# A change to a kernel

A Trainium2 kernel in raw Bass. Each change is traced through the code before it is run; then its result is given, and at the end why.

## The inputs

From the reference program:

~~~python
kernel_name = 'mk_lm_tower_d1_tok_ids1024_r4_d7b0c0'
~~~

The reference program's inputs, by name, type and shape:

~~~text
x: int32 [16, 128]
L0_tok_head_emb: float32 [2500, 256]
L0_tok_head_w: float32 [256, 256]
L0_tok_tail_emb0: float32 [12500, 64]
L0_tok_tail_lin0: float32 [64, 256]
L0_tok_tail_emb1: float32 [32500, 64]
L0_tok_tail_lin1: float32 [64, 256]
L0_tok_tail_emb2: float32 [15000, 16]
L0_tok_tail_lin2: float32 [16, 256]
L0_attn_Wq: float32 [256, 256]
L0_attn_bq: float32 [256]
L0_attn_Wk: float32 [256, 256]
L0_attn_bk: float32 [256]
L0_attn_Wv: float32 [256, 256]
L0_attn_bv: float32 [256]
L0_ffn_w1: float32 [1024, 256]
L0_ffn_conv_w: float32 [1024, 1, 3]
L0_ffn_conv_b: float32 [1024]
L0_ffn_w2: float32 [256, 1024]
~~~

## The kernel

This version passes the check below. Parts that the changes do not touch are left out, as marked.

~~~python
from contextlib import ExitStack
import concourse.bass as bass
from concourse import mybir
ALU = mybir.AluOpType
ACT = mybir.ActivationFunctionType
AX = mybir.AxisListType
F32 = mybir.dt.float32
BF16 = mybir.dt.bfloat16
I32 = mybir.dt.int32
NB = 16
L = 128
D = 256
KC = D // 128
NH = 16
HD = D // NH
NG = 4
# ... lines 17 to 22 stand in the diff
WIDTHS = [256, 64, 64, 16]
COLS = [0, 256, 320, 384, 400]
EC = [128, 128, 128, 16]
NITER = 6
LN_EPS = 1e-5
RSQRT_BITS = float(0x5F3759DF - 0x80000000)
FAR = float(1 << 24)
MAGIC = 1.5 * 2.0 ** 23
def lm_tower(nc, tok, head_emb, tail_emb0, tail_emb1, tail_emb2, wcat, wq, wk, wv, bq, bk, bv,
             w1, w2, conv_w, conv_b, out):
    tables = [head_emb, tail_emb0, tail_emb1, tail_emb2]
    with ExitStack() as ctx:
        def sb(name, shape, dt=F32):
# ... lines 36 to 42 stand in the diff
            for n in shape[2:]:
# ... lines 44 to 67 left out
        w1_q = carve("B", [128, KC, HID], BF16)
        w2_q = carve("B", [128, HC, D], BF16)
        parity = sb("parity", [128, 2])
        tok_i = sb("tok_i", [128, NB], I32)
# ... lines 72 to 78 stand in the diff
        xhat = carve("A", [128, D])
        h_row = carve("A", [128, D])
        xT = carve("A", [128, KC, L])
        qT = carve("A", [128, KC, L])
        kT = carve("A", [128, KC, 2, L])
        nmax = sb("nmax", [128, NG, GH])
        rsum = sb("rsum", [128, NG, GH])
        rinv = sb("rinv", [128, NG, GH])
        stats = sb("stats", [128, 6])
# ... lines 88 to 97 stand in the diff
        colsums = sb("colsums", [128, NB * NG, GH])
# ... lines 99 to 114 stand in the diff
        rstd2 = sb("rstd2", [128, 4])
        amax = sb("amax", [128, 2])
        aclip = sb("aclip", [128, 2])
        ainv = sb("ainv", [128, 2])
# ... lines 119 to 132 stand in the diff
        one2 = ctx.enter_context(nc.psum_tensor("one2", [128, 512], F32))
# ... lines 134 to 140 left out
        emb_loaded = sem("emb_loaded")
# ... lines 142 to 146 left out
        idx_ready = sem("idx_ready")
# ... lines 148 to 159 left out
        qk_copied = sem("qk_copied")
        v_ready = sem("v_ready")
        v_copied = sem("v_copied")
        scores_ready = sem("scores_ready")
        max_ready = sem("max_ready")
        exp_ready = sem("exp_ready")
        rinv_ready = sem("rinv_ready")
        s_ready = sem("s_ready")
        st_ready = sem("st_ready")
# ... lines 169 to 175 stand in the diff
        wq_steps = sem("wq_steps")
# ... lines 177 to 179 left out
        e0_ready = sem("e0_ready")
        q_ready = sem("q_ready")
        q_copied = sem("q_copied")
# ... lines 183 to 190 stand in the diff
        a_ready = sem("a_ready")
# ... lines 192 to 196 left out
        conv_ready = sem("conv_ready")
        silu_ready = sem("silu_ready")
# ... lines 199 to 205 left out
        y_ready = sem("y_ready")
# ... lines 207 to 212 stand in the diff
        @block.sync
        def _(sp):
            sp.dma_start(tok_i[:, :], tok).then_inc(tok_loaded, 16)
            sp.dma_start(wcat_sb[:, 0:3, :], wcat[0:384, :].rearrange("(c p) n -> p c n", p=128)).then_inc(wa_loaded, 16)
            sp.dma_start(wcat_sb[0:16, 3, :], wcat[384:400, :]).then_inc(wa_loaded, 16)
            for dst, src in ((wq_sb, wq), (wk_sb, wk), (wv_sb, wv)):
                sp.dma_start(dst[:, :, :], src.rearrange("(c p) n -> p c n", p=128)).then_inc(wb_loaded, 16)
            sp.dma_start(bq_sb[:, :], bq).then_inc(wb_loaded, 16)
            sp.dma_start(bk_sb[:, :], bk).then_inc(wb_loaded, 16)
            sp.dma_start(bv_sb[:, :], bv.partition_broadcast(128)).then_inc(wb_loaded, 16)
            sp.dma_start(cw_sb[:, :, :], conv_w).then_inc(cw_loaded, 16)
            sp.dma_start(cb_sb[:, :], conv_b).then_inc(cw_loaded, 16)
            with sp.Fori(0, NB) as b:
                sp.wait_ge(h_copied, b + 1)
                sp.dma_start(h_dram[bass.ds(b, 1)].rearrange("a l d -> (a l) d"), h_row[:, :]).then_inc(h_stored, 16)
            sp.wait_ge(h_stored, 16 * NB)
            sp.wait_ge(v_copied, NB)
            sp.dma_start(w_f.rearrange("p (c n) -> p c n", c=KC), w1.rearrange("(c p) n -> p c n", p=128)).then_inc(w1_loaded, 16)
            sp.wait_ge(w_quantized, 1)
            sp.dma_start(w_f.rearrange("p (c n) -> p c n", c=HC), w2.rearrange("(c p) n -> p c n", p=128)).then_inc(w2_loaded, 16)
            def store(b):
                sp.wait_ge(y_copied, b + 1)
                sp.dma_start(out[bass.ds(b, 1)].rearrange("a l d -> (a l) d"), y_out[:, :]).then_inc(y_stored, 16)
            def load_h(b):
                sp.dma_start(h_in[:, :], h_dram[bass.ds(b, 1)].rearrange("a l d -> (a l) d")).then_inc(h_loaded, 16)
# ... lines 238 to 249 left out
        def _(pool):
            def prepare(b):
                if not (isinstance(b, int) and b == 0):
                    pool.wait_ge(embT_ready, b)
                nc.gpsimd.tensor_copy(idx_now[:, :], idx_all[:, bass.ds(b, 1), :].rearrange("p a t -> p (a t)")).then_inc(pool_steps, 1)
                nc.gpsimd.memset(emb[:, :], 0.0).then_inc(pool_steps, 1)
                pool.wait_ge(pool_steps, 2 * b + 2)
            def gather(b):
                for t in range(4):
                    nc.gpsimd.indirect_dma_start(
                        out=emb[:, COLS[t]:COLS[t + 1]], out_offset=None, in_=tables[t],
                        in_offset=bass.IndirectOffsetOnAxis(ap=idx_now[:, t:t + 1], axis=0),
                        bounds_check=CUTS[t + 1] - CUTS[t] - 1, oob_is_err=False).then_inc(emb_loaded, 16)
# ... lines 263 to 271 left out
            pool.wait_ge(idx_ready, 1)
# ... lines 273 to 294 stand in the diff
                pe.wait_ge(emb_loaded, 64 * (n + 1))
                if not (isinstance(n, int) and n == 0):
                    pe.wait_ge(v_copied, n)
                for c in range(4):
                    mm = pe.transpose(front[0:EC[c], c * L:(c + 1) * L], emb[:, c * 128:c * 128 + EC[c]], ident[:, :])
                mm.then_inc(embT_ready, 1)
            def front_h(n):
                pe.wait_ge(embT_copied, n + 1)
                for c in range(4):
                    mm = pe.matmul(front[:, 0:D], embT[0:EC[c], c, :], wcat_sb[0:EC[c], c, :], start=(c == 0), stop=(c == 3))
                mm.then_inc(h_ready, 1)
            def front_xT(n):
                pe.wait_ge(xhat_ready, n + 1)
                for c in range(KC):
                    mm = pe.transpose(front[:, c * L:(c + 1) * L], xhat[:, c * 128:(c + 1) * 128], ident[:, :])
                mm.then_inc(xT_ready, 1)
            def front_qk(n):
                pe.wait_ge(xT_copied, n + 1)
                for m, w in enumerate((wq_sb, wk_sb)):
                    for t in range(KC):
                        o = (m * KC + t) * L
                        for c in range(KC):
                            mm = pe.matmul(front[:, o:o + L], w[:, c, t * 128:(t + 1) * 128], xT[:, c, :],
                                           start=(c == 0), stop=(c == KC - 1))
                mm.then_inc(qk_ready, 1)
            def front_v(n):
                pe.wait_ge(qk_copied, n + 1)
# ... lines 322 to 332 stand in the diff
                                       kT[r, t, :, :].rearrange("p a l -> p (a l)"), start=True, stop=True)
                        if t == KC - 1:
# ... lines 335 to 354 stand in the diff
            pe.wait_ge(wa_loaded, 16 * N_WA)
            front_h(0)
            front_xT(0)
            pe.wait_ge(wb_loaded, 16 * N_WB)
# ... lines 359 to 389 stand in the diff
            pe.wait_ge(c_steps, 5)
            pe.matmul(one2[:, 128:129], ones[0:1, :], cone[0:1, 2:3], start=True, stop=True).then_inc(cb_ready, 1)
# ... lines 392 to 401 stand in the diff
                    mm = pe.matmul(bank[g][:, i * L:(i + 1) * L], E[:, g, i, :], E[:, g, i, :], start=True, stop=True)
                mm.then_inc(q_ready, 1)
            def p_step(b, it, g):
# ... lines 405 to 426 stand in the diff
                aT_ps = one2[:, 0:KC * L // 2].bitcast(BF16)
                for c in range(KC):
                    mm = pe.transpose(aT_ps[:, c * L:(c + 1) * L], a_q[:, c * 128:(c + 1) * 128], ident_b[:, :])
                mm.then_inc(aT_ready, 1)
                pe.matmul(one1[:, 256:256 + L], ones[:, :], diag[:, 0, :], start=True, stop=True).then_inc(g1_ready, 1)
            def ff_hidden(f):
                pe.wait_ge(aT_copied, f + 1)
                for c in range(HC):
                    for k in range(KC):
                        mm = pe.matmul(pair1[:, c // 4, (c % 4) * L:(c % 4 + 1) * L], w1_q[:, k, c * 128:(c + 1) * 128],
                                       aT[:, k, :], start=(k == 0), stop=(k == KC - 1))
                mm.then_inc(hid_ready, 1)
            def ff_max(f):
                pe.wait_ge(pmax_ready, f + 1)
                pe.transpose(one2[:, 0:128], pmax[:, :], ident[:, :]).then_inc(pmaxT_ready, 1)
            def ff_rows(f):
                pe.wait_ge(s2_ready, f + 1)
                pe.matmul(one2[:, 128:128 + L], ones[:, :], diag[:, 1, :], start=True, stop=True).then_inc(s2row_ready, 1)
            def ff_out(f):
                pe.wait_ge(act_q_ready, f + 1)
                for c in range(HC):
                    mm = pe.matmul(one2[:, 256:512], act_q[:, c, :], w2_q[:, c, :], start=(c == 0), stop=(c == HC - 1))
                mm.then_inc(y_ready, 1)
            def weight_sum(k):
                pe.wait_ge(wq_steps, 5 * k + 1)
# ... lines 452 to 483 stand in the diff
            ff_rows(NB - 1)
            ff_out(NB - 1)
        @block.scalar
        def _(sc):
            def embT_copy(n):
                sc.wait_ge(embT_ready, n + 1)
                sc.activation(embT[:, 0:3, :], front[:, 0:3 * L].rearrange("p (c l) -> p c l", c=3), ACT.Copy)
                sc.activation(embT[0:16, 3, :], front[0:16, 3 * L:4 * L], ACT.Copy).then_inc(embT_copied, 1)
            def xT_copy(n):
                sc.wait_ge(xT_ready, n + 1)
                sc.activation(xT[:, :, :], front[:, 0:KC * L].rearrange("p (c l) -> p c l", c=KC), ACT.Copy).then_inc(xT_copied, 1)
            def exps(b, j):
                sc.wait_ge(max_ready, NG * b + j + 1)
                for i in range(GH):
                    ins = sc.activation(S[:, j, i, :], bank[j][:, i * L:(i + 1) * L], ACT.Exp, bias=nmax[:, j, i:i + 1],
                                        accum_out=rsum[:, j, i:i + 1])
# ... lines 500 to 528 stand in the diff
                    pass
                sc.activation(Q[:, g, :, :], bank[g][:, :].rearrange("p (i l) -> p i l", i=GH), ACT.Copy).then_inc(q_copied, 1)
# ... lines 531 to 572 stand in the diff
            dve.wait_ge(tok_loaded, 16)
            dve.tensor_copy(tok_f[:, :], tok_i[:, :]).then_inc(idx_steps, 1)
            dve.wait_ge(idx_steps, 1)
            dve.tensor_scalar(rel_f[:, 0, :], tok_f[:, :], 0.0, None, ALU.max)
            for t in range(1, 4):
                ins = dve.tensor_scalar(rel_f[:, t, :], tok_f[:, :], float(-CUTS[t]), None, ALU.add)
            ins.then_inc(idx_steps, 1)
            dve.wait_ge(idx_steps, 2)
# ... lines 581 to 587 stand in the diff
            dve.tensor_copy(ident_b[:, :], ident[:, :]).then_inc(const_steps, 1)
            dve.wait_ge(const_steps, 3)
            dve.tensor_scalar(parity[:, :], parity[:, :], 0.25, None, ALU.mult).then_inc(parity_ready, 1)
            dve.wait_ge(parity_ready, 1)
            LS = 11
            def rsqrt(var, r, steps, base):
                def then(ins, k):
                    ins.then_inc(steps, 1)
                    dve.wait_ge(steps, base + k)
                v, half, t, y = (r[:, k:k + 1] for k in range(4))
                then(dve.tensor_scalar(v, var, LN_EPS, None, ALU.add), 1)
                dve.tensor_scalar(half, v, 0.5, None, ALU.mult).then_inc(steps, 1)
                then(dve.tensor_scalar(y.bitcast(I32), v.bitcast(I32), -0.5, RSQRT_BITS, ALU.mult, ALU.add), 3)
# ... lines 601 to 613 stand in the diff
                dve.tensor_scalar(xhat[:, :], front[:, 0:D], mv[:, 0:1], rstd[:, 3:4], ALU.subtract, ALU.mult).then_inc(xhat_ready, 1)
            def qk_copy(n):
                dve.wait_ge(qk_ready, n + 1)
                if not (isinstance(n, int) and n == 0):
                    dve.wait_ge(scores_ready, NG * n)
                for t in range(KC):
                    dve.tensor_scalar(qT[:, t, :], front[:, t * L:(t + 1) * L], bq_sb[:, t:t + 1], None, ALU.add)
                for t in range(KC):
                    for a in range(2):
# ... lines 623 to 636 stand in the diff
                dve.tensor_reduce(nmax[:, j, :], bank[j][:, :].rearrange("p (i l) -> p i l", i=GH), AX.X, ALU.max, negate=True).then_inc(max_ready, 1)
            def recip(b, j):
                dve.wait_ge(exp_ready, NG * b + j + 1)
# ... lines 640 to 687 stand in the diff
            dve.tensor_copy(cmax[:, 1:2], cmax[:, 0:1]).then_inc(c_steps, 1)
            dve.wait_ge(ct_ready, 1)
            dve.tensor_reduce(cone[0:1, 0:1], one2[0:1, 0:128], AX.X, ALU.max).then_inc(c_steps, 1)
# ... lines 691 to 711 left out
            def weight_quant(k):
# ... lines 713 to 720 left out
                dve.tensor_scalar(w_f, w_f, -1.0, MAGIC, ALU.max, ALU.add).then_inc(wq_steps, 1)
                dve.wait_ge(wq_steps, 5 * k + 5)
                dve.tensor_scalar(dst, w_f, MAGIC, None, ALU.subtract).then_inc(w_quantized, 1)
            def w_step(b, it, g):
                dve.wait_ge(q_copied, NG * (NITER * b + it) + g + 1)
# ... lines 726 to 732 stand in the diff
                dve.wait_ge(h_loaded, 16 * (b + 1))
                if not (isinstance(b, int) and b == 0):
                    dve.wait_ge(y_copied, b)
                dve.tensor_tensor(h2[:, :], h_in[:, :], Y_all[:, bass.ds(b * D, D)], ALU.add).then_inc(res_steps, 1)
# ... lines 737 to 741 left out
            def step(ins):
                ins.then_inc(f_steps, 1)
# ... lines 744 to 755 left out
            def ff_scale(f, k, first):
# ... lines 757 to 761 left out
                step(dve.tensor_scalar(ascale[:, k:k + 1], ainv[:, k:k + 1], 127.0, None, ALU.mult))
                done(f, first + 3)
            def ff_absmax(f):
                done(f, 12)
                step(dve.tensor_reduce(amax[:, 0:1], xh2[:, :], AX.X, ALU.max, apply_absolute_value=True))
# ... lines 767 to 778 stand in the diff
                    dve.wait_ge(g1_copied, f + 1)
                step(dve.tensor_tensor(hid[:, 4 * half:4 * half + 4, 1:L + 1], pair1[:, half, :].rearrange("p (c l) -> p c l", c=4),
                                       rowsc[:, 0, :].unsqueeze(1).to_broadcast([128, 4, L]), ALU.mult))
            def ff_conv(f, k):
# ... lines 783 to 785 left out
                for c in range(HC):
                    if k == 0:
                        ins = dve.tensor_scalar(act[:, c, :], hid[:, c, 1:L + 1], cw_sb[:, c, 1:2], cb_sb[:, c:c + 1], ALU.mult, ALU.add)
                    else:
                        o = 0 if k == 1 else 2
                        ins = dve.scalar_tensor_tensor(out=act[:, c, :], in0=hid[:, c, o:o + L], scalar=cw_sb[:, c, o:o + 1],
# ... lines 792 to 796 left out
            def ff_pmax(f):
                dve.wait_ge(silu_ready, f + 1)
                dve.tensor_reduce(pmax[:, :], act[:, :, :].rearrange("p c l -> p l c"), AX.X, ALU.max, apply_absolute_value=True).then_inc(pmax_ready, 1)
            def ff_scale2(f):
                dve.wait_ge(pmaxT_ready, f + 1)
                step(dve.tensor_reduce(amax[:, 1:2], one2[:, 0:128], AX.X, ALU.max, apply_absolute_value=True))
                done(f, 24)
                ff_scale(f, 1, 25)
                dve.tensor_scalar(diag[:, 1, :], ident[:, :], ascale[:, 1:2], None, ALU.mult).then_inc(s2_ready, 1)
            def ff_quant2(f, k):
# ... lines 807 to 812 left out
                else:
                    dve.wait_ge(clip_steps, f + 1)
                    dve.tensor_scalar(act_q[:, :, :], act[:, :, :], MAGIC, MAGIC, ALU.add, ALU.subtract).then_inc(act_q_ready, 1)
            def ff_out(f):
                dve.wait_ge(y_ready, f + 1)
                if isinstance(f, int) and f == NB - 1:
                    dve.wait_ge(y_stored, 16 * f)
                else:
# ... lines 821 to 874 stand in the diff
# ... lines 875 to 901 left out
~~~

## The check

Each version is built for the chip and then run in the instruction-level simulator with its race detector on. The run must end, and the outputs must be finite and agree with the reference within bounds. A version can fail by a data race, a semaphore race, a deadlock, NaN or inf, wrong values, a read of memory that it has not written, or a refusal by the build. The simulator fills memory that was never written with NaN and refuses most reads of bytes that still belong to an earlier tile. The race detector takes semaphore waits and drains, with what follows from them, as order. Queue order serves between TensorE's matmuls and transposes, except in the row-tile case below; on another engine it does not order a compute instruction's write after an earlier compute instruction's read, whatever the distance. It also counts as data races, when nothing orders them, two engines on one PSUM bank and 32-partition quadrant, reads included; two matmuls from different row tiles of one tiling mode into one bank and quadrant; and two Pool instructions in which different Q7 cores both read or both write the same 16 partitions, the cores being counted from each operand's start partition. A wait on an engine's compute instruction covers its earlier compute instructions. Most reads of SBUF or PSUM bytes last written under another tensor's name are refused, padding included.

## Change 1, to the kernel above

~~~diff
--- before.py
+++ after.py
@@ -17,6 +17,7 @@
 GH = NH // NG
 GW = GH * L
 SV = L + HD
+SW = L + 2 * HD
 HID = 1024
 HC = HID // 128
 CUTS = [0, 2500, 15000, 47500, 62500]
@@ -36,7 +37,7 @@
             return ctx.enter_context(nc.sbuf_tensor(name, shape, dt))
         def sem(name):
             return ctx.enter_context(nc.semaphore(name))
-        space = sb("space", [128, 9216])
+        space = sb("space", [128, 10176])
         at = {"A": 0, "B": 0}
         def carve(phase, shape, dt=F32):
             words = shape[1]
@@ -72,7 +73,7 @@
         tok_f = sb("tok_f", [128, NB])
         rel_f = sb("rel_f", [128, 4, NB])
         neg_f = sb("neg_f", [128, 4, NB])
-        idx_all = sb("idx_all", [128, NB, 4], I32)
+        idx_all = sb("idx_all", [128, NB + 1, 4], I32)
         idx_now = sb("idx_now", [128, 4], I32)
         emb = carve("A", [128, COLS[-1]])
         embT = carve("A", [128, 4, L])
@@ -88,10 +89,12 @@
         mv = sb("mv", [128, 2])
         rstd = sb("rstd", [128, 4])
         buf1 = sb("buf1", [128, NG * GW])
-        buf2 = sb("buf2", [128, NG * GH * SV])
+        buf2 = sb("buf2", [128, NG * GH * SW])
         S = buf1[:, :].rearrange("p (j i l) -> p j i l", j=NG, i=GH)
         E = S
         stv = buf2[:, :].rearrange("p (j i l) -> p j i l", j=NG, i=GH)
+        h_in = buf2[:, NG * GW:NG * GW + D]
+        y_out = buf2[:, NG * GW + D:NG * GW + 2 * D]
         Q = buf2[:, 0:NG * GW].rearrange("p (j i l) -> p j i l", j=NG, i=GH)
         G_all = sb("G_all", [128, NB * NG, GW])
         Y_all = sb("Y_all", [128, NB * D])
@@ -99,16 +102,16 @@
         cmax = sb("cmax", [128, 2])
         cone = sb("cone", [1, 4])
         ninvc = sb("ninvc", [128, 1])
+        warm = sb("warm", [128, 1])
         wsum = sb("wsum", [128, 2])
         wmean = sb("wmean", [128, 2])
         wscale = sb("wscale", [128, 2])
         W = carve("B", [128, NG, GH, L])
+        E6 = carve("B", [128, NG, GH, L])
         hidden = carve("B", [128, HC * (L + 2) + HC * L])
         hid = hidden[:, 0:HC * (L + 2)].rearrange("p (c l) -> p c l", c=HC)
         act = hidden[:, HC * (L + 2):].rearrange("p (c l) -> p c l", c=HC)
         w_f = hidden[:, 0:KC * HID]
-        z = carve("B", [128, NG, GH, HD])
-        h_in = carve("B", [128, D])
         h2 = carve("B", [128, D])
         stats2 = sb("stats2", [128, 6])
         mv2 = sb("mv2", [128, 2])
@@ -119,14 +122,12 @@
         ascale = sb("ascale", [128, 2])
         adeq = sb("adeq", [128, 2])
         xh2 = carve("B", [128, D])
-        xr2 = carve("B", [128, D])
         a_q = carve("B", [128, D], BF16)
         aT = carve("B", [128, KC, L], BF16)
         diag = carve("B", [128, 2, 128])
         rowsc = carve("B", [128, 2, L])
         pmax = carve("B", [128, L])
         act_q = carve("B", [128, HC, L], BF16)
-        y_out = carve("B", [128, D])
         bank = [ctx.enter_context(nc.psum_tensor(f"bank{k}", [128, 512], F32)) for k in range(4)]
         pair1 = ctx.enter_context(nc.psum_tensor("pair1", [128, 2, 512], F32))
         one1 = ctx.enter_context(nc.psum_tensor("one1", [128, 512], F32))
@@ -169,7 +170,8 @@
         st_copied = sem("st_copied")
         colsum_ready = sem("colsum_ready")
         gy_ready = sem("gy_ready")
-        gy_copied = sem("gy_copied")
+        gy_copied_a = sem("gy_copied_a")
+        gy_copied_v = sem("gy_copied_v")
         c_steps = sem("c_steps")
         ct_ready = sem("ct_ready")
         cb_ready = sem("cb_ready")
@@ -183,8 +185,8 @@
         w_ready = sem("w_ready")
         e_ready = sem("e_ready")
         e_copied = sem("e_copied")
-        z_ready = sem("z_ready")
-        z_copied = sem("z_copied")
+        e6_ready = sem("e6_ready")
+        e6_copied = sem("e6_copied")
         ey_ready = sem("ey_ready")
         h2_ready = sem("h2_ready")
         f_steps = sem("f_steps")
@@ -207,6 +209,13 @@
         y_copied = sem("y_copied")
         y_stored = sem("y_stored")
         h_dram = nc.dram_tensor("h_dram", (NB, L, D), F32, kind="Internal").ap()
+        def gy_views(b, par, j):
+            gy = pair1[:, :, 0:2 * SV].rearrange("p t (a l) -> p t a l", a=2)
+            og, oy = (0, L) if par else (HD, 0)
+            g = (G_all[:, bass.ds(b * NG + j, 1), :].rearrange("p o (t a l) -> p (o t) a l", t=2, a=2), gy[:, :, :, og:og + L])
+            ys = [(Y_all[:, bass.ds(b * D + t * 128 + j * 32, 32)].rearrange("p (a d) -> p a d", a=2), gy[:, t, :, oy:oy + HD])
+                  for t in range(2)]
+            return g, ys
         block = ctx.enter_context(nc.Block())
         N_WA, N_WB = 2, 6
         IT = NITER - 1
@@ -273,22 +282,25 @@
             prepare(0)
             gather(0)
             prepare(1)
+            gather(1)
             divide(0, 0)
-            gather(1)
-            def body(b, last=False, more=True):
+            prepare(2)
+            gather(2)
+            def body(b, more=True):
                 divide(b, 1)
                 divide(b, 2)
                 if more:
-                    prepare(b + 2)
+                    prepare(b + 3)
                 divide(b, 3)
                 if more:
-                    gather(b + 2)
-                if not last:
+                    gather(b + 3)
+                if not (isinstance(b, int) and b == NB - 1):
                     divide(b + 1, 0)
             with pool.Fori(0, NB - 2) as b:
                 body(b)
             body(NB - 2, more=False)
-            body(NB - 1, last=True, more=False)
+            body(NB - 1, more=False)
+            pool.wait_ge(emb_loaded, 64 * (NB + 1))
         @block.tensor
         def _(pe):
             def front_embT(n):
@@ -322,11 +334,12 @@
                 for c in range(KC):
                     mm = pe.matmul(front[:, 0:D], xT[:, c, :], wv_sb[:, c, :], start=(c == 0), stop=(c == KC - 1))
                 mm.then_inc(v_ready, 1)
-            def scores(n):
-                pe.wait_ge(qk_copied, n + 1)
-                if not (isinstance(n, int) and n == 0):
-                    pe.wait_ge(exp_ready, NG * n)
-                for t in range(KC):
+            def scores(n, t=None):
+                if t in (None, 0):
+                    pe.wait_ge(qk_copied, n + 1)
+                    if not (isinstance(n, int) and n == 0):
+                        pe.wait_ge(exp_ready, NG * n)
+                for t in range(KC) if t is None else (t,):
                     for j in range(NG):
                         r = slice(32 * j, 32 * j + 32)
                         mm = pe.matmul(bank[j][:, t * 2 * L:(t + 1) * 2 * L], qT[r, t, :],
@@ -335,20 +348,23 @@
                             mm.then_inc(scores_ready, 1)
             def transpose_s(b, j):
                 pe.wait_ge(s_ready, NG * b + j + 1)
-                if j > 0:
+                if j > 0 or (isinstance(b, int) and b > 0):
                     pe.wait_ge(st_copied, NG * b + j)
                 for i in range(GH):
                     mm = pe.transpose(one1[:, i * L:(i + 1) * L], S[:, j, i, :], ident[:, :])
                 mm.then_inc(st_ready, 1)
-            def gram(b, j):
+            def gram(b, par, j):
                 pe.wait_ge(st_copied, NG * b + j + 1)
-                if j == 0:
-                    pe.wait_ge(v_copied, b + 1)
-                else:
-                    pe.wait_ge(gy_copied, NG * b + j)
+                if j in (1, 2):
+                    pe.wait_ge(gy_copied_a, 2 * b + j)
+                elif j == 3:
+                    pe.wait_ge(gy_copied_v, 2 * b + 1)
+                elif isinstance(b, int) and b > 0:
+                    pe.wait_ge(gy_copied_v, 2 * b)
                 for i in range(GH):
                     t, a = i // 2, i % 2
-                    mm = pe.matmul(pair1[:, t, a * SV:(a + 1) * SV], stv[:, j, i, 0:L], stv[:, j, i, :], start=True, stop=True)
+                    mm = pe.matmul(pair1[:, t, a * SV:(a + 1) * SV], stv[:, j, i, HD:HD + L],
+                                   stv[:, j, i, par * HD:par * HD + SV], start=True, stop=True)
                 mm.then_inc(gy_ready, 1)
             pe.wait_ge(ident_ready, 1)
             front_embT(0)
@@ -359,31 +375,41 @@
             front_qk(0)
             scores(0)
             front_v(0)
-            def body(b, last=False):
-                n = b + 1
-                if not last:
+            front_embT(1)
+            front_h(1)
+            front_xT(1)
+            front_qk(1)
+            front_v(1)
+            def body(b, par, ahead=True):
+                n = b + 2
+                last = isinstance(b, int) and b == NB - 1
+                if ahead:
                     front_embT(n)
                 transpose_s(b, 0)
-                if not last:
+                if ahead:
                     front_h(n)
                 transpose_s(b, 1)
-                gram(b, 0)
+                gram(b, par, 0)
                 if not last:
+                    scores(b + 1, 0)
+                transpose_s(b, 2)
+                gram(b, par, 1)
+                if ahead:
                     front_xT(n)
-                transpose_s(b, 2)
                 if not last:
+                    scores(b + 1, 1)
+                if ahead:
                     front_qk(n)
-                gram(b, 1)
                 transpose_s(b, 3)
-                if not last:
-                    scores(n)
-                gram(b, 2)
-                if not last:
+                gram(b, par, 2)
+                if ahead:
                     front_v(n)
-                gram(b, 3)
-            with pe.Fori(0, NB - 1) as b:
-                body(b)
-            body(NB - 1, last=True)
+                gram(b, par, 3)
+            with pe.Fori(0, NB - 2, 2) as b:
+                body(b, 0)
+                body(b + 1, 1)
+            body(NB - 2, 0, ahead=False)
+            body(NB - 1, 1, ahead=False)
             pe.wait_ge(c_steps, 2)
             pe.transpose(one2[0:1, 0:128], cmax[:, 1:2], ident[:, :]).then_inc(ct_ready, 1)
             pe.wait_ge(ones_ready, 1)
@@ -392,10 +418,8 @@
             def q_step(b, it, g):
                 if it == 0:
                     pe.wait_ge(e0_ready, NG * b + g + 1)
-                    if g == 3 and not (isinstance(b, int) and b == 0):
-                        pass
                     if not (isinstance(b, int) and b == 0):
-                        pe.wait_ge(z_copied, NG * (b - 1) + g + 1)
+                        pe.wait_ge(e6_copied, NG * (b - 1) + g + 1)
                 else:
                     pe.wait_ge(e_copied, NG * (IT * b + it - 1) + g + 1)
                 for i in range(GH):
@@ -405,22 +429,18 @@
                 pe.wait_ge(w_ready, NG * (NITER * b + it) + g + 1)
                 for i in range(GH):
                     mm = pe.matmul(bank[g][:, i * L:(i + 1) * L], Q[:, g, i, :], W[:, g, i, :], start=True, stop=True)
-                mm.then_inc(e_ready, 1)
+                mm.then_inc(e_ready if it < IT else e6_ready, 1)
             def head_cols(g, i):
                 o = (i // 2) * 128 + g * 32 + (i % 2) * HD
                 return o
-            def z_step(b, g):
-                pe.wait_ge(w_ready, NG * (NITER * b + IT) + g + 1)
-                for i in range(GH):
-                    mm = pe.matmul(bank[g][:, i * HD:(i + 1) * HD], W[:, g, i, :],
-                                   Y_all[:, bass.ds(b * D + head_cols(g, i), HD)], start=True, stop=True)
-                mm.then_inc(z_ready, 1)
-            def ey_step(b, g):
-                pe.wait_ge(z_copied, NG * b + g + 1)
-                for i in range(GH):
+            def ey_step(b, k):
+                g = k // 2
+                if k % 2 == 0:
+                    pe.wait_ge(e6_copied, NG * b + g + 1)
+                for i in (2 * (k % 2), 2 * (k % 2) + 1):
                     o = head_cols(g, i)
-                    mm = pe.matmul(one1[:, o:o + HD], Q[:, g, i, :], z[:, g, i, :], start=True, stop=True)
-                if g == NG - 1:
+                    mm = pe.matmul(one1[:, o:o + HD], E6[:, g, i, :], Y_all[:, bass.ds(b * D + o, HD)], start=True, stop=True)
+                if k == 7:
                     mm.then_inc(ey_ready, 1)
             def ff_inputs(f):
                 pe.wait_ge(a_ready, f + 1)
@@ -452,32 +472,32 @@
                 pe.matmul(one2[:, k:k + 1], ones[:, :], wsum[:, k:k + 1], start=True, stop=True).then_inc(wsum_ready, 1)
             def batch(b, ff=True):
                 f = b - 1
-                for it in range(IT):
+                for it in range(NITER):
                     for g in range(NG):
                         q_step(b, it, g)
+                        if ff and it == 0:
+                            ey_step(f, g)
+                        if ff and (it, g) == (2, 2):
+                            ff_inputs(f)
                         if not ff and it in (2, 4) and g == 0:
                             weight_sum(it // 2 - 1)
-                        if ff and it == 1 and g == 0:
-                            ff_inputs(f)
-                        if ff and it == 1 and g == 3:
-                            ff_hidden(f)
-                        if ff and it == 4 and g == 0:
-                            ff_max(f)
                     for g in range(NG):
                         p_step(b, it, g)
-                for g in range(NG):
-                    q_step(b, IT, g)
-                    if ff and g == 1:
-                        ff_rows(f)
-                for g in range(NG):
-                    z_step(b, g)
-                for g in range(NG):
-                    ey_step(b, g)
+                        if ff and it == 0:
+                            ey_step(f, NG + g)
+                        if ff and (it, g) == (2, 1):
+                            ff_hidden(f)
+                        if ff and (it, g) == (4, 1):
+                            ff_max(f)
+                        if ff and (it, g) == (4, 3):
+                            ff_rows(f)
                 if ff:
                     ff_out(f)
             batch(0, ff=False)
             with pe.Fori(1, NB) as b:
                 batch(b)
+            for k in range(2 * NG):
+                ey_step(NB - 1, k)
             ff_inputs(NB - 1)
             ff_hidden(NB - 1)
             ff_max(NB - 1)
@@ -500,29 +520,47 @@
                 ins.then_inc(exp_ready, 1)
             def st_copy(b, j):
                 sc.wait_ge(st_ready, NG * b + j + 1)
-                sc.activation(stv[:, j, :, 0:L], one1[:, :].rearrange("p (i l) -> p i l", i=GH), ACT.Copy).then_inc(st_copied, 1)
+                sc.activation(stv[:, j, :, HD:HD + L], one1[:, :].rearrange("p (i l) -> p i l", i=GH), ACT.Copy).then_inc(st_copied, 1)
+            def gy_copy_a(b, par, j):
+                sc.wait_ge(gy_ready, NG * b + j + 1)
+                g, ys = gy_views(b, par, j)
+                sc.activation(g[0], g[1], ACT.Copy)
+                for y in ys:
+                    ins = sc.activation(y[0], y[1], ACT.Copy)
+                ins.then_inc(gy_copied_a, 1)
             embT_copy(0)
             xT_copy(0)
             exps(0, 0)
+            embT_copy(1)
             exps(0, 1)
-            def body(b, last=False):
-                n = b + 1
-                if not last:
+            xT_copy(1)
+            exps(0, 2)
+            def body(b, par, ahead=True):
+                n = b + 2
+                last = isinstance(b, int) and b == NB - 1
+                if ahead:
                     embT_copy(n)
-                exps(b, 2)
                 st_copy(b, 0)
                 exps(b, 3)
                 st_copy(b, 1)
+                gy_copy_a(b, par, 0)
+                st_copy(b, 2)
+                gy_copy_a(b, par, 1)
+                if ahead:
+                    xT_copy(n)
                 if not last:
-                    xT_copy(n)
-                st_copy(b, 2)
+                    exps(b + 1, 0)
+                    exps(b + 1, 1)
                 st_copy(b, 3)
                 if not last:
-                    exps(n, 0)
-                    exps(n, 1)
-            with sc.Fori(0, NB - 1) as b:
-                body(b)
-            body(NB - 1, last=True)
+                    exps(b + 1, 2)
+            with sc.Fori(0, NB - 2, 2) as b:
+                body(b, 0)
+                body(b + 1, 1)
+            body(NB - 2, 0, ahead=False)
+            body(NB - 1, 1, ahead=False)
+            sc.wait_ge(e0_ready, 1)
+            sc.activation(warm[:, :], ninvc[:, :], ACT.Silu)
             def q_copy(b, it, g):
                 sc.wait_ge(q_ready, NG * (NITER * b + it) + g + 1)
                 if it > 0:
@@ -531,42 +569,48 @@
             def e_copy(b, it, g):
                 sc.wait_ge(e_ready, NG * (IT * b + it) + g + 1)
                 sc.activation(E[:, g, :, :], bank[g][:, :].rearrange("p (i l) -> p i l", i=GH), ACT.Copy, scale=0.25).then_inc(e_copied, 1)
-            def z_copy(b, g):
-                sc.wait_ge(z_ready, NG * b + g + 1)
-                sc.activation(z[:, g, :, :], bank[g][:, 0:GH * HD].rearrange("p (i d) -> p i d", i=GH), ACT.Copy).then_inc(z_copied, 1)
+            def e6_copy(b, g):
+                sc.wait_ge(e6_ready, NG * b + g + 1)
+                sc.activation(E6[:, g, :, :], bank[g][:, :].rearrange("p (i l) -> p i l", i=GH), ACT.Copy, scale=0.25).then_inc(e6_copied, 1)
             def ff_inputs(f):
                 sc.wait_ge(aT_ready, f + 1)
                 sc.activation(aT[:, :, :], one2[:, 0:KC * L // 2].bitcast(BF16).rearrange("p (c l) -> p c l", c=KC), ACT.Copy).then_inc(aT_copied, 1)
                 sc.wait_ge(g1_ready, f + 1)
                 sc.activation(rowsc[:, 0, :], one1[:, 256:256 + L], ACT.Copy).then_inc(g1_copied, 1)
-            def ff_silu(f):
-                sc.wait_ge(conv_ready, f + 1)
-                sc.activation(act[:, :, :], act[:, :, :], ACT.Silu).then_inc(silu_ready, 1)
+            def ff_silu(f, half):
+                if half == 0:
+                    sc.wait_ge(conv_ready, f + 1)
+                a = act[:, 4 * half:4 * half + 4, :]
+                ins = sc.activation(a, a, ACT.Silu)
+                if half == 1:
+                    ins.then_inc(silu_ready, 1)
             def ff_rows(f):
                 sc.wait_ge(s2row_ready, f + 1)
                 sc.activation(rowsc[:, 1, :], one2[:, 128:128 + L], ACT.Copy).then_inc(s2row_copied, 1)
             def batch(b, ff=True):
                 f = b - 1
-                for it in range(IT):
+                for it in range(NITER):
                     for g in range(NG):
                         q_copy(b, it, g)
-                        if ff and it == 1 and g == 1:
-                            ff_inputs(f)
+                        if ff and (it, g) == (4, 0):
+                            ff_silu(f, 1)
+                    if ff and it == 2:
+                        ff_inputs(f)
                     for g in range(NG):
-                        e_copy(b, it, g)
-                        if ff and it == 2 and g == 3:
-                            ff_silu(f)
-                for g in range(NG):
-                    q_copy(b, IT, g)
-                    if ff and g == 2:
+                        if it < IT:
+                            e_copy(b, it, g)
+                        else:
+                            e6_copy(b, g)
+                    if ff and it == 3:
+                        ff_silu(f, 0)
+                    if ff and it == 4:
                         ff_rows(f)
-                for g in range(NG):
-                    z_copy(b, g)
             batch(0, ff=False)
             with sc.Fori(1, NB) as b:
                 batch(b)
             ff_inputs(NB - 1)
-            ff_silu(NB - 1)
+            ff_silu(NB - 1, 0)
+            ff_silu(NB - 1, 1)
             ff_rows(NB - 1)
         @block.vector
         def _(dve):
@@ -581,7 +625,8 @@
             dve.tensor_scalar(neg_f[:, :, :], rel_f[:, :, :], 0.0, FAR, ALU.is_lt, ALU.mult).then_inc(idx_steps, 1)
             dve.tensor_scalar(rel_f[:, :, :], rel_f[:, :, :], 0.0, FAR, ALU.max, ALU.min).then_inc(idx_steps, 1)
             dve.wait_ge(idx_steps, 4)
-            dve.tensor_tensor(idx_all[:, :, :].rearrange("p b t -> p t b"), rel_f[:, :, :], neg_f[:, :, :], ALU.max).then_inc(idx_ready, 1)
+            dve.memset(idx_all[:, NB, :], int(FAR))
+            dve.tensor_tensor(idx_all[:, 0:NB, :].rearrange("p b t -> p t b"), rel_f[:, :, :], neg_f[:, :, :], ALU.max).then_inc(idx_ready, 1)
             dve.wait_ge(ident_ready, 1)
             dve.tensor_reduce(parity[:, 0:1], ident[:, :].rearrange("p (g a d) -> p a g d", a=2, d=HD)[:, 0], AX.XY, ALU.add)
             dve.tensor_reduce(parity[:, 1:2], ident[:, :].rearrange("p (g a d) -> p a g d", a=2, d=HD)[:, 1], AX.XY, ALU.add).then_inc(const_steps, 1)
@@ -601,13 +646,15 @@
                 for k in range(3):
                     then(dve.tensor_scalar(t, y, y, half, ALU.mult, ALU.mult), 4 + 2 * k)
                     then(dve.tensor_scalar(y, t, 1.5, y, ALU.subtract, ALU.mult), 5 + 2 * k)
-            def layernorm(n):
+            def layernorm(n, between=None):
                 dve.wait_ge(h_ready, n + 1)
                 if not (isinstance(n, int) and n == 0):
                     dve.wait_ge(h_stored, 16 * n)
                 dve.bn_stats(stats[:, :], front[:, 0:D]).then_inc(ln_steps, 1)
                 dve.wait_ge(ln_steps, LS * n + 1)
                 dve.tensor_copy(h_row[:, :], front[:, 0:D]).then_inc(h_copied, 1)
+                if between:
+                    between()
                 dve.bn_aggr(mv[:, :], stats[:, :]).then_inc(ln_steps, 1)
                 dve.wait_ge(ln_steps, LS * n + 2)
                 rsqrt(mv[:, 1:2], rstd, ln_steps, LS * n + 2)
@@ -623,14 +670,15 @@
                         o = (KC + t) * L
                         ins = dve.tensor_scalar(kT[:, t, a, :], front[:, o:o + L], bk_sb[:, t:t + 1], parity[:, a:a + 1], ALU.add, ALU.mult)
                 ins.then_inc(qk_copied, 1)
-            def v_copy(n):
+            def v_copy(n, par):
+                o = par * (HD + L)
                 dve.wait_ge(v_ready, n + 1)
-                if not (isinstance(n, int) and n == 0):
-                    dve.wait_ge(gy_ready, NG * n)
+                if not (isinstance(n, int) and n < 2):
+                    dve.wait_ge(gy_ready, NG * (n - 1))
                 for t in range(KC):
                     src = front[:, t * 128:(t + 1) * 128].rearrange("p (j a d) -> p j a d", j=NG, a=2)
                     bias = bv_sb[:, t * 128:(t + 1) * 128].rearrange("p (j a d) -> p j a d", j=NG, a=2)
-                    ins = dve.tensor_tensor(stv[:, :, 2 * t:2 * t + 2, L:SV], src, bias, ALU.add)
+                    ins = dve.tensor_tensor(stv[:, :, 2 * t:2 * t + 2, o:o + HD], src, bias, ALU.add)
                 ins.then_inc(v_copied, 1)
             def rowmax(b, j):
                 dve.wait_ge(scores_ready, NG * b + j + 1)
@@ -640,48 +688,56 @@
                 dve.reciprocal(rinv[:, j, :], rsum[:, j, :]).then_inc(rinv_ready, 1)
             def colsum(b, j):
                 dve.wait_ge(st_copied, NG * b + j + 1)
-                dve.tensor_reduce(colsums[:, bass.ds(b * NG + j, 1), :].rearrange("p a i -> p (a i)"), stv[:, j, :, 0:L], AX.X, ALU.add).then_inc(colsum_ready, 1)
-            def gy_copy(b, j):
+                dve.tensor_reduce(colsums[:, bass.ds(b * NG + j, 1), :].rearrange("p a i -> p (a i)"), stv[:, j, :, HD:HD + L], AX.X, ALU.add).then_inc(colsum_ready, 1)
+            def gy_copy_v(b, par, j):
                 dve.wait_ge(gy_ready, NG * b + j + 1)
-                gy = pair1[:, :, 0:2 * SV].rearrange("p t (a l) -> p t a l", a=2)
-                dve.tensor_copy(G_all[:, bass.ds(b * NG + j, 1), :].rearrange("p o (t a l) -> p (o t) a l", t=2, a=2), gy[:, :, :, 0:L])
-                for t in range(2):
-                    ins = dve.tensor_copy(Y_all[:, bass.ds(b * D + t * 128 + j * 32, 32)].rearrange("p (a d) -> p a d", a=2), gy[:, t, :, L:SV])
-                ins.then_inc(gy_copied, 1)
+                g, ys = gy_views(b, par, j)
+                dve.tensor_copy(g[0], g[1])
+                for y in ys:
+                    ins = dve.tensor_copy(y[0], y[1])
+                ins.then_inc(gy_copied_v, 1)
             layernorm(0)
             dve.wait_ge(wb_loaded, 16 * N_WB)
             qk_copy(0)
             for j in range(NG):
                 rowmax(0, j)
+            v_copy(0, 0)
             recip(0, 0)
-            v_copy(0)
-            def body(b, last=False):
-                n = b + 1
-                recip(b, 1)
-                if not last:
-                    layernorm(n)
+            layernorm(1)
+            recip(0, 1)
+            qk_copy(1)
+            v_copy(1, 1)
+            def body(b, par, ahead=True):
+                n = b + 2
+                last = isinstance(b, int) and b == NB - 1
                 recip(b, 2)
                 colsum(b, 0)
-                gy_copy(b, 0)
-                recip(b, 3)
+                if ahead:
+                    layernorm(n, lambda: recip(b, 3))
+                else:
+                    recip(b, 3)
                 colsum(b, 1)
+                colsum(b, 2)
                 if not last:
+                    for j in range(3):
+                        rowmax(b + 1, j)
+                if ahead:
                     qk_copy(n)
-                gy_copy(b, 1)
+                gy_copy_v(b, par, 2)
                 if not last:
-                    for j in range(NG):
-                        rowmax(n, j)
-                colsum(b, 2)
-                gy_copy(b, 2)
+                    recip(b + 1, 0)
+                    rowmax(b + 1, 3)
                 colsum(b, 3)
+                gy_copy_v(b, par, 3)
+                if ahead:
+                    v_copy(n, par)
                 if not last:
-                    recip(n, 0)
-                gy_copy(b, 3)
-                if not last:
-                    v_copy(n)
-            with dve.Fori(0, NB - 1) as b:
-                body(b)
-            body(NB - 1, last=True)
+                    recip(b + 1, 1)
+            with dve.Fori(0, NB - 2, 2) as b:
+                body(b, 0)
+                body(b + 1, 1)
+            body(NB - 2, 0, ahead=False)
+            body(NB - 1, 1, ahead=False)
             dve.wait_ge(colsum_ready, NB * NG)
             dve.tensor_reduce(cmax[:, 0:1], colsums[:, :, :], AX.XY, ALU.max).then_inc(c_steps, 1)
             dve.wait_ge(c_steps, 1)
@@ -726,7 +782,7 @@
                 if it > 0:
                     dve.wait_ge(e_ready, NG * (IT * b + it - 1) + g + 1)
                 elif not (isinstance(b, int) and b == 0):
-                    dve.wait_ge(z_ready, NG * (b - 1) + g + 1)
+                    dve.wait_ge(e6_ready, NG * (b - 1) + g + 1)
                 dve.scalar_tensor_tensor(out=W[:, g, :, :], in0=E[:, g, :, :], scalar=3.0, in1=Q[:, g, :, :],
                                          op0=ALU.mult, op1=ALU.add).then_inc(w_ready, 1)
             def attention_out(b):
@@ -767,12 +823,12 @@
                 done(f, 13)
                 ff_scale(f, 0, 14)
             def ff_round(f):
-                step(dve.tensor_scalar(xr2[:, :], xh2[:, :], ascale[:, 0:1], 127.0, ALU.mult, ALU.min))
+                step(dve.tensor_scalar(xh2[:, :], xh2[:, :], ascale[:, 0:1], 127.0, ALU.mult, ALU.min))
                 done(f, 18)
-                step(dve.tensor_scalar(xr2[:, :], xr2[:, :], -128.0, MAGIC, ALU.max, ALU.add))
+                step(dve.tensor_scalar(xh2[:, :], xh2[:, :], -128.0, MAGIC, ALU.max, ALU.add))
                 dve.tensor_scalar(diag[:, 0, :], ident[:, :], adeq[:, 0:1], None, ALU.mult)
                 done(f, 19)
-                dve.tensor_scalar(a_q[:, :], xr2[:, :], MAGIC, None, ALU.subtract).then_inc(a_ready, 1)
+                dve.tensor_scalar(a_q[:, :], xh2[:, :], MAGIC, None, ALU.subtract).then_inc(a_ready, 1)
             def ff_dequant(f, half):
                 if half == 0:
                     dve.wait_ge(hid_ready, f + 1)
@@ -821,54 +877,61 @@
                     dve.wait_ge(h_loaded, 16 * (f + 2))
                 dve.scalar_tensor_tensor(out=y_out[:, :], in0=one2[:, 256:512], scalar=adeq[:, 1:2], in1=h2[:, :],
                                          op0=ALU.mult, op1=ALU.add).then_inc(y_copied, 1)
-            def ff_at(f, it, g):
-                if (it, g) == (0, 0):
-                    ff_norm(f)
-                if (it, g) == (0, 1):
-                    ff_absmax(f)
-                if (it, g) == (0, 2):
-                    ff_round(f)
-                if (it, g) == (1, 2):
-                    ff_dequant(f, 0)
-                if (it, g) == (1, 3):
-                    ff_dequant(f, 1)
-                if it == 2 and g < 3:
-                    ff_conv(f, g)
-                if (it, g) == (3, 1):
-                    ff_pmax(f)
-                if (it, g) == (4, 1):
-                    ff_scale2(f)
             def batch(b, ff=True, last=False):
                 f = b - 1
                 for it in range(IT):
+                    if ff and it == 3:
+                        ff_dequant(f, 0)
+                        ff_dequant(f, 1)
+                        ff_conv(f, 0)
                     for g in range(NG):
                         w_step(b, it, g)
-                    if ff:
-                        for g in range(NG):
-                            ff_at(f, it, g)
-                    elif it in (1, 3):
+                        if ff and (it, g) == (1, 0):
+                            attention_out(f)
+                        if ff and (it, g) == (4, 1):
+                            ff_pmax(f)
+                    if ff and it == 1:
+                        ff_norm(f)
+                        ff_absmax(f)
+                        ff_round(f)
+                    if ff and it == 3:
+                        ff_conv(f, 1)
+                        ff_conv(f, 2)
+                    if ff and it == 4:
+                        ff_scale2(f)
+                    if not ff and it in (1, 3):
                         weight_abs(it // 2)
-                    elif it in (2, 4):
+                    if not ff and it in (2, 4):
                         weight_quant(it // 2 - 1)
                 for g in range(NG):
                     w_step(b, IT, g)
-                    if not last:
-                        dve.wait_ge(w_ready, NG * (NITER * b + IT) + g + 1)
+                    if ff and g == 1:
+                        ff_quant2(f, 0)
+                if ff:
+                    ff_quant2(f, 1)
+                    ff_quant2(f, 2)
+                if not last:
+                    dve.wait_ge(w_ready, NG * (NITER * b + IT) + NG)
+                    for g in range(NG):
                         e0(b + 1, g)
                 if ff:
-                    for k in range(3):
-                        ff_quant2(f, k)
                     ff_out(f)
-                attention_out(b)
             dve.wait_ge(h_stored, 16 * NB)
             batch(0, ff=False)
             with dve.Fori(1, NB - 1) as b:
                 batch(b)
             batch(NB - 1, last=True)
             f = NB - 1
-            for it in range(IT):
-                for g in range(NG):
-                    ff_at(f, it, g)
+            attention_out(f)
+            ff_norm(f)
+            ff_absmax(f)
+            ff_round(f)
+            ff_dequant(f, 0)
+            ff_dequant(f, 1)
+            for k in range(3):
+                ff_conv(f, k)
+            ff_pmax(f)
+            ff_scale2(f)
             for k in range(3):
                 ff_quant2(f, k)
             ff_out(f)
~~~

### Trace

1. The hunks in order.
- `SW = L + 2*HD` = 160; `space` grows from 9216 to 10176 words.
- `idx_all` gets a 17th row.
- `buf2` becomes [128, 2560]. `h_in` and `y_out` move to its words 2048..2303 and 2304..2559.
- `z` and `xr2` go; `E6` and `warm` arrive.
- `gy_copied` splits into `_a` and `_v`; `z_*` semaphores become `e6_*`; `gy_views` is added.
- Pool runs three gathers ahead, to index 16.
- PE, ACT and DVE run two batches ahead, with V slots by parity.
- The solver's last product is now Q·W, copied to `E6`; `ey_step` multiplies `E6` by Y.
- The feed-forward stages, `attention_out` and `ff_round` are moved or renamed.

2. Space. The printed B carves are 1024+1024 (w1_q, w2_q), 2048+2048 (W, E6), 2064 (hidden), 256+256 (h2, xh2), 128+128 (a_q, aT), 256+256 (diag, rowsc), 128 (pmax) and 512 (act_q). They total 10128 of 10176 words. Big tensors in bytes: G_all 131072, Y_all 16384, buf1 8192, buf2 10240, space 40704, colsums 1024, together 207616. Against about 212,800 this leaves about 5,200. Printed small tensors take about 1.4 KB. The unseen ident, ones and bias tensors have plausible sizes near 2.5 KB, but their lines are left out. No overflow is shown.

3. Parity layout. With par 0, V is at 0:16 and rhs is 0:144, so Y lands at 0 and G at 16; `og, oy = HD, 0` agrees. With par 1, V is at 144:160 and rhs is 16:160, so G lands at 0 and Y at 128; `(0, L)` agrees. `v_copy(n, par)` waits `gy_ready` ≥ 4(n-1), so gram(n-2) has finished with that slot. The other slot is disjoint.

4. Is V(b) ready, now that gram lost its `v_copied` wait? In the loop `front_embT(b+2)` waits `v_copied` ≥ b+2, covering V(b). gram(14) is covered by `front_embT(15)`. gram(15,0) waits `gy_copied_v` ≥ 30, which is `gy_copy_v(14,3)`, later on DVE than `v_copy(15)`. Covered.

5. pair1 reuse. gram(b,1) and gram(b,2) wait `gy_copied_a` 2b+1 and 2b+2; gram(b,3) waits `gy_copied_v` 2b+1. In the loop gram(b,0) has no direct wait, but `v_copied` ≥ b+2 follows `gy_copy_v(b-1,3)` on DVE. Batches 14 and 15 wait 28 and 30 explicitly. No two engines meet in the bank.

6. Deadlock, body 0. PE: embT(2), transpose 0, h(2), transpose 1, gram 0, scores(1,0). The last waits exp_ready ≥ 4, given by ACT `exps(0,3)`, which stands before `st_copy(0,1)`. DVE's `layernorm(2)` contains `recip(0,3)`, which needs that same exp. Then transpose 2, gram 1, xT(2), scores(1,1), qk(2). DVE rowmax(1,0..2) needs only scores(1,1). gram(0,3) needs `st_copy(0,3)`, behind `exps(1,1)`, which needs the first two of those rowmaxes. No cycle; body 13 is alike with n = 15.

7. S, `stv` and `colsum`. `st_copy(b,0)` follows divide(b,0), hence `recip(b,0)`, which DVE issues after colsum(b-1,0..2). Block 3 follows `recip(b,3)`, after `colsum(b-1,3)`. `exps(b+1,0..2)` follow scores(b+1,1), after transpose_s(b,2) on PE. Ordered.

8. The extra gather. Pool body 13 does `prepare(16)`, whose memset waits `embT_ready` ≥ 16, then `gather(16)` with every index 2^24, beyond all four bounds, so no row should be moved. Does its destination meet B writes? `emb` lies in `space`, reused in phase B, and only Pool waits `emb_loaded` ≥ 1088. The memset reaches DVE through `pool_steps` and then `s_ready`. The DMA itself is not ordered before the first W writes. If the detector counts a destination whose rows are all dropped, this is a race; as bytes, nothing is written. It remains a possible fault only.

9. `h_in` and `y_out` in `buf2`. Their words belonged to block 3 of `stv`, last read by gram and colsum of batch 15. The `load_h` call sites are left out, but sp waits `w_quantized` ≥ 1 before the w2 load, and that increment lies in solver batch 0. `attention_out(f)` still precedes `ff_out(f)` and follows `ff_out(f-1)`, so the h2_ready and y_copied counts keep their sequence.

10. Solver semaphores. `e_ready` has 20 increments per batch, `e6_ready` 4. `q_step(b,0,g)` waits `e6_copied` 4(b-1)+g+1 before overwriting bank g; `w_step(b,0,g)` waits `e6_ready` for W. E6 is read by `ey_step(f)` before PE issues p_step(b,5), and `e6_copy(b)` waits on that. ey uses one1 in iteration 0, `attention_out` reads it in iteration 1, and `ff_inputs` writes it after `a_ready`. Ordered.

11. Feed-forward placement, batch 1. PE waits `a_ready` after q(2,2); DVE gives it after w(1,3). `ff_hidden` waits `aT_copied`, which ACT gives after q_copy(2,3), already issued by PE. The silu halves, `ff_pmax` after w(4,1), `ff_max` after p(4,1), `ff_scale2` and both `ff_rows` form a forward chain. `xh2` in place is fenced by done(18) and done(19). `warm` reads `ninvc` after `e0_ready`, which follows its DVE write.

12. Values of the last product. Every iteration uses E' = 0.25·Q·(3E+Q). Before the change the last one was z = W·Y, copied by `z_copy` with no scale, then one1 = Q·z = Q·W·Y, four times E6·Y. The passing kernel must then supply 0.25 where one1 enters h2, inside `attention_out`.

13. Does the change move that factor? `e6_copy` has `ACT.Copy, scale=0.25`, so one1 is now 0.25·Q·W·Y, a quarter of its old value. The lines that consume one1, 737 to 741, are left out and have no diff hunk, so they are unchanged. `ey_step` and Y_all add no factor of 4. The correction term is therefore a quarter of the passing kernel's. h2 differs by three quarters of that term, finite, before the norm and int8 rounding. Its size depends on how far six iterations shrink the residual; components with small singular values keep a residual near one.

14. Ranking. Ordering, counts and space close on the printed lines. The scale mismatch is met on every schedule and shows as wrong finite values, unless the residual term is below the bounds. The dropped-row gather is a weaker alternative, as a race. The forecast is wrong values, with real room for a pass.

Verdict before the run: it gives wrong values (chance of passing: 40 in 100).

### Result

The version failed with a data race.

~~~text
RaceCondition: Single-core race (core 0)
WRITE(space) without proper synchronization with prior op WRITE(space) that updates emb_loaded to 1040, but this WRITE only waited on emb_loaded >= 1024. The prior op is SDMA packets on SWDGE queue 0 (qPoolDynamic) engines 0,1,2,3,4,5,6,7,8,9,10,11,12,13,14,15 (#64 on engine 0).
Prior Instruction I-212 :  PL DMACopy out=[dt.float32@space_set+2816:[[10176, 128], [1, 256]]] in=[dt.float32@in_head_emb_set:[[256, 2500], [1, 256]], dt.int32@idx_now_set:[[4, 128], [1, 1]], R[Pool_val_2499_210]] queue=qPoolDynamic mode=Copy oob_is_err=False cce_op=AluOpType.bypass single_packet=False ant_dge_precooked=False  update:S[emb_loaded]+=16
Current Instruction I-2674 : DVE TensorScalarPtr wait:S[q_copied]>=2 out=[dt.float32@space_set+2560:[[10176, 128], [1, 512]]] in=[dt.float32@buf1_set+512:[[2048, 128], [1, 512]], 3, dt.float32@buf2_set+512:[[2560, 128], [1, 512]]] op0=AluOpType.mult reverse0=False op1=AluOpType.add reverse1=False apply_transpose=False is_tensor_scalar_addr=False is_scalar_tensor_tensor=True is_tensor_tensor_scan=False negate_second_output=False  update:S[w_ready]++1
~~~

## Trying a fix

Step 8 found this: I-212, a `gather(16)` DMA raising `emb_loaded` to 1040, may write space+2816 while DVE I-2674, waiting only to 1024, writes W from 2560. DVE needs 1088 before phase B. Steps 12 and 13 also call for an unscaled `E6`.

~~~diff
--- before.py
+++ after.py
@@ -572,5 +572,5 @@
             def e6_copy(b, g):
                 sc.wait_ge(e6_ready, NG * b + g + 1)
-                sc.activation(E6[:, g, :, :], bank[g][:, :].rearrange("p (i l) -> p i l", i=GH), ACT.Copy, scale=0.25).then_inc(e6_copied, 1)
+                sc.activation(E6[:, g, :, :], bank[g][:, :].rearrange("p (i l) -> p i l", i=GH), ACT.Copy).then_inc(e6_copied, 1)
             def ff_inputs(f):
                 sc.wait_ge(aT_ready, f + 1)
@@ -918,4 +918,5 @@
                     ff_out(f)
             dve.wait_ge(h_stored, 16 * NB)
+            dve.wait_ge(emb_loaded, 64 * (NB + 1))
             batch(0, ff=False)
             with dve.Fori(1, NB - 1) as b:
~~~

All 17 gathers raise `emb_loaded` by 64, so 1088 is the final count and orders every gather DMA before W. Pool issues the last gather after `embT_ready` reaches 16, independent of the solver, so no cycle appears. An unscaled `E6` gives one1 the old product Q·W·Y, which unchanged `attention_out` expects. The remaining risk is a hidden ordering fault in the feed-forward or the moved `h_in` and `y_out`, whose left-out lines cannot be checked. Chance of passing: 76 in 100.

The patched version passed the check.

The run confirms that the patched version passes the simulated check; it was not run on a chip. The DVE wait cures the race by holding DVE's solver batches, and with them every write of `W`, until `gather(16)` ends. Dropping `scale=0.25` was not tested alone, so no run shows that it was needed. "which unchanged `attention_out` expects" guesses at left-out lines. Dropping the scale also takes back part of a line of the change. No other printed carve written in phase B covers `emb`.

## Why change 1 failed

The check's rule decides: two writes to the same bytes need a wait or a drain between them, unless both are TensorE's matmuls or transposes (the row-tile case aside), and the message shows that a gather's destination counts even when all its indices are past the bounds. Before the change the last gather was 15, and `front_embT(15)` waits for it, so DVE inherited that order through PE. The change added a gather that only Pool waits for.

If rows past the bounds write nothing, a chip would lose no data here.

The trace in hindsight. Step 8 found the place, then set it aside with "as bytes, nothing is written", although the check's text makes no exception for indices that select no row. It did not set the counts 1024 and 1088, or the words of `emb` and `W`, side by side.

Step 14 was wrong to say that ordering closes on the printed lines; step 8 had left it open.

Steps 12 and 13 carried the forecast. The factor of 4 between Q·W·Y and 0.25·Q·W·Y is counted correctly, but the size of that term was never bounded and its consumer is left out. The failing run stopped at the race before any comparison of values, and the patched version changed the scale together with the wait, so these runs do not settle whether the scaled product would fail.

To carry over. When a change adds a DMA, even one whose data nobody uses, find which engine waits for its completion count, and see that every later write to its destination's bytes, under any name, is ordered after that wait. The check treats a gather's destination in SBUF as written even if every index is out of bounds.
